# A change to a kernel

A Trainium2 kernel in raw Bass. Each change is traced through the code before it is run; then its result is given, and at the end why.

## The inputs

From the reference program:

~~~python
kernel_name = 'mk_adaln_ffn_d1_seqx_r2_bef02c'
_drawn_inputs = setup_inputs
def setup_inputs(seed: int=0):
    np.random.seed(seed)
    _w = jnp.asarray
    def _rec_inputs():
        import jax
        import jax.numpy as jnp
        _rk = jax.random.key(seed)
        x = -0.000125 + 0.9999 * jax.random.normal(jax.random.fold_in(_rk, 1), (8, 512, 2048), jnp.float32)
        _lenS = 512 - jax.random.randint(jax.random.fold_in(_rk, 7), (8,), 0, max(1, 512 // 4) + 1, jnp.int32)
        _lenS2 = 512 - jax.random.randint(jax.random.fold_in(_rk, 8), (8,), 0, max(1, 512 // 4) + 1, jnp.int32)
        itok_B_3_7 = jax.random.randint(jax.random.fold_in(_rk, 11), (8,), 3, 8, jnp.int32)
        return (x, itok_B_3_7)
    x, itok_B_3_7 = _rec_inputs()
    def _L0_cond_setup():
        import jax, jax.numpy as jnp
        import numpy as np
        RANK = 16
        ALPHA = 16.0
        SCALING = ALPHA / RANK
        N_ADAPTERS = 8
        IN_F = 2048
        OUT_F = 2048
        BATCH = 4
        SEQ = 1024
        key = jax.random.key(seed)
        kx, ka, kb, ki = jax.random.split(key, 4)
        x = jax.random.normal(kx, (BATCH, SEQ, IN_F), dtype=jnp.float32)
        A = jax.random.normal(ka, (N_ADAPTERS, OUT_F, RANK), dtype=jnp.float32) * 0.02
        B = jax.random.normal(kb, (N_ADAPTERS, RANK, IN_F), dtype=jnp.float32) * 0.02
        adapter_ids = jax.random.randint(ki, (BATCH,), 0, N_ADAPTERS, dtype=jnp.int32)
        return {'x': x, 'A': A, 'B': B, 'adapter_ids': adapter_ids}
    _L0_cond_all = _L0_cond_setup()
    _L0_cond_in = {k: v for k, v in _L0_cond_all.items() if k in ('A', 'B')}
    del _L0_cond_all
    def _L0_ffn_setup():
        import jax, jax.numpy as jnp
        import numpy as np
        TOP_K = 2
        SCALING = 32.0 / 64.0
        key = jax.random.key(seed)
        ks = jax.random.split(key, 6)
        Bsz, S, Din, Dout, R, E = (4, 1024, 2048, 2048, 64, 16)
        x = jax.random.normal(ks[0], (Bsz, S, Din), dtype=jnp.float32)
        base_w = jax.random.normal(ks[1], (Dout, Din), dtype=jnp.float32) * 0.02
        base_b = jax.random.normal(ks[2], (Dout,), dtype=jnp.float32) * 0.02
        A = jax.random.normal(ks[3], (R, Din), dtype=jnp.float32) * (1.0 / np.sqrt(Din))
        B = jax.random.normal(ks[4], (E, Dout, R), dtype=jnp.float32) * 0.02
        router_w = jax.random.normal(ks[5], (E, Din), dtype=jnp.float32) * 0.02
        return {'x': x, 'base_w': base_w, 'base_b': base_b, 'A': A, 'B': B, 'router_w': router_w}
    _L0_ffn_all = _L0_ffn_setup()
    _L0_ffn_in = {k: v for k, v in _L0_ffn_all.items() if k in ('base_w', 'base_b', 'A', 'B', 'router_w')}
    del _L0_ffn_all
    return {'x': x, 'itok_B_3_7': itok_B_3_7, 'L0_cond_A': _L0_cond_in['A'], 'L0_cond_B': _L0_cond_in['B'], 'L0_ffn_base_w': _L0_ffn_in['base_w'], 'L0_ffn_base_b': _L0_ffn_in['base_b'], 'L0_ffn_A': _L0_ffn_in['A'], 'L0_ffn_B': _L0_ffn_in['B'], 'L0_ffn_router_w': _L0_ffn_in['router_w']}
def setup_inputs(seed=0):
    import zlib
    import numpy as np
    out = dict(_drawn_inputs(seed))
    spreads = {}
    factors = {'L0_ffn_base_b': 2.768, 'L0_ffn_A': 8.0, 'L0_ffn_B': 8.0, 'L0_ffn_router_w': 8.0}
    for name, (base, spread) in spreads.items():
        noise = np.random.default_rng([zlib.crc32(name.encode()), seed]).standard_normal(out[name].shape)
        drawn = base * np.exp(spread * noise) if base else spread * noise
        out[name] = jnp.asarray(drawn.astype(out[name].dtype))
    for name, factor in factors.items():
        out[name] = (out[name] * factor).astype(out[name].dtype)
    return out
~~~

## The kernel

This version passes the check below. Parts that the changes do not touch are left out, as marked.

~~~python
from contextlib import ExitStack
import concourse.bass as bass
from concourse import mybir
F32 = mybir.dt.float32
F32R = mybir.dt.float32r
I32 = mybir.dt.int32
U32 = mybir.dt.uint32
ALU = mybir.AluOpType
ACT = mybir.ActivationFunctionType
AX = mybir.AxisListType
P = 128
BANK = 512
RING = 4
XRING = 8
def adaln_ffn(nc, x, itok, cond_A, cond_B, base_w, base_b, ffn_A, ffn_B, router_w, out):
    NB, T, D = x.shape
    NAD, _, RK = cond_A.shape
    E, O, R = ffn_B.shape
    NT = T // P
    NC = D // BANK
    KD = D // P
    KC = KD // NC
    OC = O // BANK
    EH = E // 2
    NP = E // 2
    MT = OC * NT
    assert T == BANK and NB * RK == P and NAD * RK == P and 2 * R == P and EH * RK == P and D == O
    W_GROUPS = O // (NT * P)
    NW = W_GROUPS * KD
    TB_R, TB = 2 * RK, 3 * RK
    SQ = 32
    RS = (R + E + SQ - 1) // SQ
    NQ = P // SQ
    XD = D // NQ // 2
    BK = 2 * RK
    ET = BANK // P
    EG = 4
    GROUPS = E // EG * OC
    PER_C = E // EG
    KH = KD // 2
    PIECES = 2 * W_GROUPS
    WB = 4
    x_v = x.rearrange("b (t p) d -> b p t d", p=P)
    out_v = out.rearrange("b (t p) d -> b p t d", p=P)
    w_q = base_w.rearrange("(g t l) (q d) -> g q l t d", t=BANK // SQ, l=SQ, q=NQ)
    bexp_v = ffn_B.rearrange("(i a q) (c p t) r -> c q i p a (t r)", q=2, a=EG, c=OC, t=ET)
    condb_v = cond_B.rearrange("n k d -> (n k) d").rearrange("(t l) (q d) -> q l t d", l=SQ, q=NQ)
    ffna_v = ffn_A.rearrange("(t l) (q d) -> q l t d", l=SQ, q=NQ)
    x_0 = x[0].rearrange("(t l) (q d) -> q l t d", l=SQ, q=NQ)
    x_q = x.rearrange("b (t l) (q g d) -> b g q l t d", l=SQ, q=NQ, g=2)
    condA_q = cond_A.rearrange("n (q a l r) k -> n q l a (r k)", q=NQ, l=SQ, r=2)
    with ExitStack() as ctx:
        def sb(name, shape, dt=F32):
            return ctx.enter_context(nc.sbuf_tensor(name, shape, dt))
        def sem(name):
            return ctx.enter_context(nc.semaphore(name))
        def f32(ap):
            return ap.bitcast(F32)
        g_dram = nc.dram_tensor("g_hilo", (2, P, O), F32, kind="Internal").ap()
        xbuf = [sb(f"xbuf{q}", [P, NT, D]) for q in range(2)]
        xres = xbuf[1]
        xquad = xbuf[0][:, :, :].rearrange("p t d -> p (t d)").rearrange("p (g t d) -> p g t d", g=2, d=XD)
        bexpT = sb("bexpT", [P, OC, NP, BANK])
        with (nc.sbuf_tensor("early", [P, 2, KD // RING, BANK], F32) as early,
              nc.sbuf_tensor("early_u", [P, 2, 2, EG, ET * R], F32) as early_u):
            wT = early[:, 0, :, :]
            e_early = [early_u[:, q, l, :, :] for q, l in ((1, 0), (1, 1), (0, 1))]
            a_t = early[:, 1, :, :].rearrange("p l o -> p (l o)").rearrange("p (s m) -> p s m", s=KD)
        h_r = sb("h_r", [P, 2, 2, 2, BANK], F32R)
        u_r = sb("u_r", [P, 2, 2, 2, T], F32R)
        sbx_r = sb("sbx_r", [P, 2, T], F32R)
        gm_r = sb("gm_r", [P, O], F32R)
        xT = sb("xT", [P, XRING, T])
# ... lines 74 to 97 left out
        def carve(at, n):
            return flat[:, at:at + n]
        conda_q = carve(0, D).rearrange("p (n a f) -> p n a f", n=NAD, f=2 * RK)
        condb_q = carve(D, D).rearrange("p (t d) -> p t d", t=P // SQ)
        ffna_q = carve(2 * D, RS * BANK).rearrange("p (t d) -> p t d", t=RS)
        ffnaT = carve(3 * D, KD * RS * SQ).rearrange("p (s m) -> p s m", s=KD)
        xquad0 = carve(4 * D, 4 * D).rearrange("p (t d) -> p t d", d=BANK)
        e_in = e_early + [xT[:, XRING // 2:XRING // 2 + 2, :].rearrange("p a t -> p (a t)")
                          .rearrange("p (a m) -> p a m", a=EG)]
        w_in = [xbuf[b][:, :, :].rearrange("p t d -> p (t d)").rearrange("p (h t d) -> p h t d", h=2, d=XD)[:, h]
                for b, h in ((1, 0), (1, 1), (0, 0), (0, 1))]
        bias_n = xT[:, XRING // 2:, :].rearrange("p a t -> p (a t)")
        bT_all = xT[:, 0:XRING // 2, :].rearrange("p a t -> p (a t)").rearrange("p (j n k) -> p j n k", n=NAD, k=RK)
        grT = tmp[0:E, :, :].rearrange("e a t -> e (a t)").rearrange("e (b g k) -> e b g k", b=NB, k=RK)
        g_out = [f32(u_r[:, 0, 0, :, :])] * (W_GROUPS - 1) + [tmp[:, :, :]]
        ps = ctx.enter_context(nc.psum_tensor("ps", [P, 8, BANK], F32))
        HB, ACC, MISC, BXB = 2, 4, 6, 7
        s_const, s_idn, s_masks, s_iota = sem("const"), sem("idn"), sem("masks"), sem("iota")
        s_tok, s_conda, s_condb, s_small, s_bias = sem("tok"), sem("conda"), sem("condb"), sem("small"), sem("bias")
        s_load = [sem(f"w_loaded{k}") for k in range(WB)]
        s_ein = [sem(f"expert_in{k}") for k in range(4)]
        s_ef, s_ec = sem("experts_flipped"), sem("experts_copied")
        s_store = [sem(f"store{c}") for c in range(OC)]
        s_xres = [sem(f"xres{c}") for c in range(NC)]
        s_x0 = sem("x0_loaded")
        s_xquad = [sem(f"xquad{g}") for g in range(2)]
        s_gst, s_gm = sem("g_stored"), [sem(f"gm{c}") for c in range(NC)]
        s_biashi, s_biaslo = sem("bias_hi"), sem("bias_lo")
        s_a = sem("a_copied")
        s_wt, s_wmm = sem("w_transposed"), sem("w_used")
        s_ghi, s_glo = sem("g_hi"), sem("g_lo")
        s_fat, s_bT, s_bsel = sem("ffna_transposed"), sem("b_transposed"), sem("b_selected")
        s_sm, s_grs, s_sel, s_table = sem("ga_gr"), sem("gr_copied"), sem("gr_spread"), sem("table_done")
        s_cur = sem("cur")
        s_xe, s_bxq = sem("x_transposed"), sem("bx_products")
# ... lines 133 to 140 left out
        DVE_PER_FRONT = 17
        def need(eng, s, v):
            if v > 0:
                eng.wait_ge(s, v)
        class Batch:
            def __init__(self, n):
                self.n, self.half, self.q = n, n // 2, n % 2
        def batches(step):
            for n in range(NB):
                step(Batch(n), Batch(n + 1) if n + 1 < NB else None)
        def is_last(f):
            return f.n + 1 >= NB
        X_AT = {38 + i: (2 * i, 2 * i + 1) for i in range(8)}
        BX_AFTER = {42: 4, 46: 8}
        SLOT_AT = {47: 8, 49: 9, 52: 10, 54: 11, 56: 12, 59: 13, 61: 14}
        SLOT_LAG = 2
        GA_AFTER, SEL_AFTER = 21, 24
        AT_AT, BT_AT, FA_AT, GA_AT, SEL_AT = 3, 12, 20, 23, 27
        H_AFTER = 61
        E_AT = {18: 0, 21: 1, 24: 2, 27: 3, 31: 4, 35: 5, 39: 6, 43: 7, 48: 8, 52: 9, 55: 10, 59: 11}
        E_LATE = {0: 12, 1: 13, 3: 14, 5: 15}
        E_SLOT = (0, 1, 2, 0, 1, 2, 0, 1, 2, 0, 1, 3, 0, 1, 0, 1)
        E_FIRST, E_FRESH, EIN_AT = 3, 11, 48
        GHI_AT, GLO_AT = 17, 19
        PIECE_AT = {4: 4, 12: 5, 20: 6, 28: 7}
        X0_AT, XRES_AT, XQ_AT = 4, 52, 60
        EB = 0
        def e_where(g):
            return g // PER_C, g // 2 % 2, g % 2
        def e_users(g):
            return [k for k in range(g) if E_SLOT[k] == E_SLOT[g]]
        def e_next(g):
            return [k for k in range(g + 1, GROUPS) if E_SLOT[k] == E_SLOT[g]][:1]
        def load_experts(eng, g):
            c, q, i = e_where(g)
            if e_users(g):
                eng.wait_ge(s_ef, e_users(g)[-1] + 1)
            elif g == E_FRESH:
                eng.wait_ge(s_bxq, KD)
            eng.dma_start(e_in[E_SLOT[g]], bexp_v[c, q, i]).then_inc(s_ein[E_SLOT[g]], 16)
        def load_small(eng, qs):
            for q in qs:
                eng.dma_start(ffna_q[q * SQ:(q + 1) * SQ, 0:R // SQ, :], ffna_v[q]).then_inc(s_small, 16)
                eng.dma_start(ffna_q[q * SQ:q * SQ + E, R // SQ, :], router_w[:, q * BANK:(q + 1) * BANK])\
                   .then_inc(s_small, 16)
        def load_cond_b(eng, qs):
            for q in qs:
                eng.dma_start(condb_q[q * SQ:(q + 1) * SQ], condb_v[q]).then_inc(s_condb, 16)
        T_AT = {m: (2 * m, 2 * m + 1) for m in range(8)}
        BX_BEFORE = {4: range(0, 8), 8: range(8, 16)}
        REFILL_AT = {4: 0, 8: 1}
        H_LO_AT = 1
        BXP_AT = 8
        SPREAD_AT, MAX_AT, EXP_AT, TOP_AT, COMB_AT, COMBK_AT = 9, 9, 9, 10, 11, 12
        CT_AT = UP_AT = {13: 0, 14: 1}
        def load_xquad(eng, b, g, qs):
            for q in qs:
                eng.dma_start(xquad[q * SQ:(q + 1) * SQ, g], x_q[b, g, q]).then_inc(s_xquad[g], 16)
        def load_x0(eng, qs):
            for q in qs:
                eng.dma_start(xquad0[q * SQ:(q + 1) * SQ], x_0[q]).then_inc(s_x0, 16)
        def load_w(eng, n, qs):
            need(eng, s_wt, (n - WB + 1) * KH)
            for q in qs:
                eng.dma_start(w_in[n % WB][q * SQ:(q + 1) * SQ], w_q[n // 2, q, :, :, n % 2 * XD:(n % 2 + 1) * XD])\
                   .then_inc(s_load[n % WB], 16)
        def load_xres(eng, b, c):
            eng.dma_start(xres[:, :, c * BANK:(c + 1) * BANK],
                          x_v[b, :, :, c * BANK:(c + 1) * BANK]).then_inc(s_xres[c], 16)
        def xquad_free(eng, f, g):
            eng.wait_ge(s_xe, f.n * KD + (g + 1) * KD // 2)
        def load_cond_a(eng, ns):
            for n in ns:
                for q in range(NQ):
                    eng.dma_start(conda_q[q * SQ:(q + 1) * SQ, n, :, :], condA_q[n, q]).then_inc(s_conda, 16)
        def adapter(eng, b):
            return eng.value_load(tok[0:1, b:b + 1], min_val=0, max_val=NAD - 1)
        block = ctx.enter_context(nc.Block())
        @block.sync
        def _(sp):
            def store_g(g):
                sp.wait_ge(s_glo, g + 1)
                sp.dma_start(g_dram[:, :, g * BANK:(g + 1) * BANK].rearrange("l p o -> p l o"),
                             g_out[g]).then_inc(s_gst, 16)
            def load_gm(b, c):
                for rep in range(2):
                    for l in range(2):
                        row = (2 * rep + l) * RK
                        sp.dma_start(f32(gm_r[row:row + RK, c * BANK:(c + 1) * BANK]),
                                     g_dram[l, b * RK:(b + 1) * RK, c * BANK:(c + 1) * BANK]).then_inc(s_gm[c], 16)
            load_w(sp, 0, (0, 1))
            for row in (64, 96):
                sp.dma_start(bias_n[row:row + 1, :], base_b.rearrange("(a o) -> a o", a=1)).then_inc(s_bias, 16)
            load_cond_a(sp, range(0, NAD // 2))
            load_w(sp, 1, (0, 1))
            load_cond_b(sp, (0, 1))
            load_experts(sp, 0)
            sp.wait_ge(s_const, 1)
            load_small(sp, (0, 1))
            load_w(sp, 2, (0, 1))
            load_experts(sp, 1)
            load_w(sp, 3, (0, 1))
            load_experts(sp, 2)
            load_w(sp, 4, (0, 1))
            load_x0(sp, (0, 1))
            load_w(sp, 5, (0, 1))
            store_g(0)
            load_w(sp, 6, (0, 1))
            load_w(sp, 7, (0, 1))
            store_g(1)
            sp.wait_ge(s_gst, 32)
            for c in range(2):
                load_gm(0, c)
            sp.wait_ge(s_wt, 6 * KH)
            for c in range(0, OC, 2):
                load_xres(sp, 0, c)
            store_g(2)
            sp.wait_ge(s_wt, 7 * KH)
            load_xquad(sp, 1, 0, (0, 1))
            sp.wait_ge(s_gst, 48)
            load_gm(0, 2)
            sp.wait_ge(s_wt, 8 * KH)
            load_xquad(sp, 1, 1, (0, 1))
            store_g(3)
            sp.wait_ge(s_gst, 64)
            load_gm(0, 3)
            def step(b, f):
                for c in range(OC):
                    if f is None and c == OC - 1:
                        for t in range(NT):
                            sp.wait_ge(s_out, b.n * MT + NT * c + t + 1)
                            sp.dma_start(out_v[b.n, :, t, c * BANK:(c + 1) * BANK],
                                         xres[:, t, c * BANK:(c + 1) * BANK]).then_inc(s_store[c], 16)
                        continue
                    if f is not None and c < 2 and not is_last(f):
# ... lines 276 to 278 left out
                    sp.dma_start(out_v[b.n, :, :, c * BANK:(c + 1) * BANK],
                                 xres[:, :, c * BANK:(c + 1) * BANK]).then_inc(s_store[c], 16)
                    if f is None:
                        continue
# ... lines 283 to 292 left out
                sp.wait_ge(s_store[c], 16 * NB + (16 * (NT - 1) if c == OC - 1 else 0))
        @block.gpsimd
        def _(pool):
            pool.memset(ffna_q[:, R // SQ, :], 0.0).then_inc(s_const, 1)
            pool.wait_ge(s_const, 1)
            pool.memset(ident[:, :], 0.0).then_inc(s_idn, 1)
            pool.wait_ge(s_idn, 1)
            pool.affine_select(out=ident[:, :], in_=ident[:, :], compare_op=ALU.not_equal, fill=1.0, base=0,
                               pattern=[[-1, P]], channel_multiplier=1).then_inc(s_idn, 1)
            fills = [(f32(gm_r[64:P, :]), 0.0), (table[:, :, :], 0.0), (f32(sbx_r[64:P, :, :]), 1.0)]
            pool.wait_ge(s_idn, 2)
            for n, (where, value) in enumerate(fills):
                pool.memset(where, value).then_inc(s_const, 1)
                pool.wait_ge(s_const, n + 2)
            pool.iota(iota_e[:, :], [[1, E]], base=0, channel_multiplier=0,
                      allow_small_or_imprecise_dtypes=True).then_inc(s_iota, 1)
            pool.wait_ge(s_iota, 1)
            pool.wait_ge(s_tok, 16)
            ids = [adapter(pool, b) for b in range(NB)]
            pool.wait_ge(s_bias, 32)
            for n, row in enumerate((64, 96)):
                pool.tensor_copy(gm_r[row:row + 1, :], bias_n[row:row + 1, :]).then_inc(s_biashi, 1)
                pool.wait_ge(s_biashi, n + 1)
            pool.tensor_tensor(gm_r[96:97, :], bias_n[96:97, :], f32(gm_r[96:97, :]), ALU.subtract)\
                .then_inc(s_biaslo, 1)
            pool.wait_ge(s_bT, KC)
            pool.wait_ge(s_biaslo, 1)
            for b in range(NB):
                pool.tensor_copy(bT[:, :, b // 2, b % 2 * RK:(b % 2 + 1) * RK],
                                 bT_all[:, :, bass.ds(ids[b], 1), :].rearrange("p j n k -> p j (n k)"))\
                    .then_inc(s_bsel, 1)
            def front(f):
                pool.wait_ge(s_table, 4)
                need(pool, s_h, (f.n - 1) * 2 * OC)
                need(pool, s_lg, f.n - 1)
                pool.tensor_copy(cur[:, f.q, :], table[:, f.n, :]).then_inc(s_cur, 1)
                pool.wait_ge(s_cur, f.n + 1)
                pool.wait_ge(s_sbhi, f.n + 1)
                pool.tensor_tensor(sbx_r[32:64, f.q, :], bx[32:64, :], f32(sbx_r[32:64, f.q, :]), ALU.subtract)\
                    .then_inc(s_sblo, 1)
                pool.wait_ge(s_sblo, f.n + 1)
                if f.n == 0:
                    pool.wait_ge(s_ef, E_FRESH)
                for h in range(2):
                    pool.wait_ge(s_uhi, f.n * 2 + h + 1)
                    pool.tensor_tensor(u_r[:, f.q, 1, h, :], tmp[:, h, :], f32(u_r[:, f.q, 0, h, :]),
                                       ALU.subtract).then_inc(s_ulo, 1)
            pool.wait_ge(s_biaslo, 1)
            front(Batch(0))
            def step(b, f):
                if f is not None:
                    front(f)
            batches(step)
        @block.scalar
        def _(act):
            def copy(dst, src):
                return act.activation(dst, src, ACT.Copy)
            act.dma_start(tok[:, :], itok.rearrange("(a b) -> a b", a=1)).then_inc(s_tok, 16)
            load_w(act, 0, (2, 3))
            load_cond_a(act, range(NAD // 2, NAD))
            load_w(act, 1, (2, 3))
            load_cond_b(act, (2, 3))
            act.wait_ge(s_const, 1)
            load_small(act, (2, 3))
            load_w(act, 2, (2, 3))
            load_w(act, 3, (2, 3))
            act.wait_ge(s_idn, 2)
            act.activation(mx[:, 0:1], ident[:, 0:1], ACT.Copy)
            def copy_experts(g):
                act.wait_ge(s_ef, g + 1)
                for k in e_next(g):
                    load_experts(act, k)
                for at, there, count in ((0, s_a, NB), (0, s_bT, KC), (1, s_fat, 2), (1, s_sm, 1),
                                         (2, s_xe, KD)):
                    if g == PER_C * at:
                        act.wait_ge(there, count)
                c, q, i = e_where(g)
                src = ps[:, EB:EB + 2, :].rearrange("p b o -> p (b o)")\
                    .rearrange("p (a h m) -> p a m h", a=EG, h=2)
                dst = bexpT[q * R:(q + 1) * R, c, i * EG:(i + 1) * EG, :].rearrange("r a (m h l) -> r l a m h", h=2, l=2)
                for l in range(2):
                    ins = copy(dst[:, l], src[l * R:(l + 1) * R])
                ins.then_inc(s_ec, 1)
            def g_hi(g):
                act.wait_ge(s_wmm, (g + 1) * KD)
                need(act, s_gst, 16 * g)
                if g == W_GROUPS - 1:
                    act.wait_ge(s_ulo, 2)
                copy(g_out[g][:, 0, :].bitcast(F32R), ps[:, ACC + g % 2, :]).then_inc(s_ghi, 1)
            def h_hi(b, c):
                for h in range(2):
                    act.wait_ge(s_h, (b.n * OC + c) * 2 + h + 1)
                    if h == 0:
                        need(act, s_acc, (b.n * OC + c - 1) * NT)
                    copy(h_r[:, c % 2, 0, h, :], ps[:, HB + h, :]).then_inc(s_hhi, 1)
            def slot(f, m, refill=True):
                if refill and m in REFILL_AT and not is_last(f):
                    xquad_free(act, f, REFILL_AT[m])
                    load_xquad(act, f.n + 1, REFILL_AT[m], range(NQ // 2, NQ))
                if m == BXP_AT:
                    act.wait_ge(s_bxq, f.n * KD + KD)
                    if f.n == 1:
                        act.wait_ge(s_gst, 16 * W_GROUPS)
                    need(act, s_ulo, f.n * 2)
                    copy(bxp, ps[:, BXB, :]).then_inc(s_bxp, 1)
                if m == EXP_AT:
                    act.wait_ge(s_lm, f.n + 1)
                    act.activation(ex[:, :, :], ex[:, :, :], ACT.Exp).then_inc(s_exp, 1)
                if m == SPREAD_AT:
                    act.wait_ge(s_rep, f.n + 1)
                    need(act, s_up, f.n * 2)
                    need(act, s_sblo, f.n)
                    copy(bx[:, :], ps[:, BXB, :]).then_inc(s_bx, 1)
                    act.wait_ge(s_bx, f.n + 1)
                    need(act, s_acc, (f.n - 1) * MT)
                    copy(sbx_r[0:64, f.q, :], bx[0:64, :]).then_inc(s_sbhi, 1)
                if m == COMBK_AT:
                    act.wait_ge(s_comb, f.n + 1)
                    for a in range(2):
                        copy(combk[:, 2 * a:2 * a + 2].rearrange("p t e k -> p (t e) k"),
                             comb[:, 2 * a:2 * a + 2].rearrange("p t e -> p (t e)").unsqueeze(2)
                             .to_broadcast([P, 2 * E, RK])).then_inc(s_combk, 1)
                if m in UP_AT:
                    h = UP_AT[m]
                    act.wait_ge(s_up, f.n * 2 + h + 1)
                    if f.n == 1:
                        act.wait_ge(s_ef, GROUPS)
                    copy(u_r[:, f.q, 0, h, :], tmp[:, h, :]).then_inc(s_uhi, 1)
            first = Batch(0)
            for n in range(NW):
                if n in PIECE_AT:
                    load_w(act, PIECE_AT[n], (2, 3))
                if n == X0_AT:
                    load_x0(act, (2, 3))
                if n == EIN_AT:
                    load_experts(act, E_FRESH)
                if n == XRES_AT:
                    act.wait_ge(s_wt, 6 * KH)
                    for c in range(1, OC, 2):
                        load_xres(act, 0, c)
                if n == XQ_AT:
                    act.wait_ge(s_wt, 7 * KH)
                    load_xquad(act, 1, 0, (2, 3))
                if n == NW - 1:
                    act.wait_ge(s_wt, NW)
                    load_xquad(act, 1, 1, (2, 3))
                if n >= GHI_AT and n % KD == GHI_AT % KD:
                    g_hi(n // KD - 1)
                if n in E_AT:
                    copy_experts(E_AT[n])
                if n in SLOT_AT:
                    if SLOT_AT[n] in UP_AT:
                        act.wait_ge(s_gst, 16 * (W_GROUPS - 1))
                    slot(first, SLOT_AT[n], False)
            g_hi(W_GROUPS - 1)
            act.wait_ge(s_wmm, NW)
            h_hi(first, 0)
            def step(b, f):
                for c in range(OC):
                    for t in range(NT):
                        if t == H_LO_AT:
                            if c < OC - 1:
                                h_hi(b, c + 1)
                            elif f is not None:
                                h_hi(f, 0)
                        if b.n == 0 and c * NT + t in E_LATE:
                            copy_experts(E_LATE[c * NT + t])
                        if f is not None:
                            slot(f, c * NT + t)
            batches(step)
        @block.vector
        def _(dve):
# ... lines 465 to 475 left out
            def take_a():
                dve.wait_ge(s_conda, 16 * NAD * NQ)
                for b in range(NB):
                    dve.tensor_copy(a_t[:, :, b * RK:(b + 1) * RK].rearrange("p (a r) k -> p a r k", r=2),
                                    conda_q[:, bass.ds(ids[b], 1), :, :]
                                    .rearrange("p n a (r k) -> p (n a) r k", r=2)).then_inc(s_a, 1)
            def ffna_transposes():
                dve.wait_ge(s_small, 2 * NQ * 16)
                by_r = ffna_q.rearrange("p t (a l r) -> p r a t l", l=SQ, r=2)
                to_r = ffnaT.rearrange("p (a r) (t l) -> p r a t l", r=2, l=SQ)
                for r in range(2):
                    dve.transpose(to_r[:, r], by_r[:, r]).then_inc(s_fat, 1)
            def w_transpose(n):
                g, s = n // KD, n % KD
                piece = n // KH
                if n % KH == 0:
                    dve.wait_ge(s_load[piece % WB], (piece // WB + 1) * NQ * 16)
                need(dve, s_wmm, n - RING + 1)
                if n == 0:
                    dve.wait_ge(s_const, 1)
                src = w_in[piece % WB].rearrange("p t (a l r) -> p a r t l", l=SQ, r=2)[:, n % KH // 2, n % 2]
                dve.transpose(wT[:, n % RING, :].rearrange("p (t l) -> p t l", l=SQ), src).then_inc(s_wt, 1)
            def b_transposes():
                dve.wait_ge(s_condb, 16 * NQ)
                for i in range(KC):
                    dve.transpose(bT_all[:, 4 * i:4 * i + 4, :, :].rearrange("p j n k -> p j (n k)")
                                  .rearrange("p j (t l) -> p j t l", l=SQ),
                                  condb_q[:, :, i * P:(i + 1) * P].rearrange("p t (j l) -> p j t l", l=SQ))\
                       .then_inc(s_bT, 1)
            def take_ga():
                dve.wait_ge(s_const, 3)
                dve.wait_ge(s_sm, 1)
                ga = ps[:, MISC, 0:P].rearrange("p (b k) -> p b k", b=NB)
# ... lines 509 to 513 left out
            def take_sel():
# ... lines 515 to 517 left out
                for q in range(2):
                    dve.tensor_scalar(to_q[:, q], by_q[:, q], mask[:, q:q + 1], None, ALU.mult)\
                       .then_inc(s_table, 1)
            def g_lo(g):
                dve.wait_ge(s_ghi, g + 1)
                dve.tensor_tensor(g_out[g][:, 1, :].bitcast(F32R), ps[:, ACC + g % 2, :], g_out[g][:, 0, :],
                                  ALU.subtract).then_inc(s_glo, 1)
            def h_lo(b, c):
                for h in range(2):
# ... lines 527 to 529 left out
            def x_transpose(f, j):
                g, i = j // (KD // 2), j % (KD // 2)
                if f.n == 0:
                    src = xquad0[:, :, j * SQ:(j + 1) * SQ]
                    if j == 0:
                        dve.wait_ge(s_x0, NQ * 16)
                else:
                    src = xquad[:, g, :, i * SQ:(i + 1) * SQ]
                    if i == 0:
                        dve.wait_ge(s_xquad[g], f.n * NQ * 16)
                if j == 0:
                    need(dve, s_ct, f.n * 2)
                if f.n == 1 and j == XRING // 2:
                    dve.wait_ge(s_ef, E_FRESH + 1)
                need(dve, s_bxq, f.n * KD + j - XRING + 1)
                dve.transpose(xT[:, j % XRING, :].rearrange("p (t l) -> p t l", l=SQ), src).then_inc(s_xe, 1)
            def slot(f, m, x_too=True):
                base = f.n * DVE_PER_FRONT
                at = {MAX_AT: 0, TOP_AT: 1, COMB_AT: 10}.get(m, 0)
                count = [at]
                def link(ins):
                    count[0] += 1
                    return ins.then_inc(s_dve, 1)
                def after(n=None):
                    dve.wait_ge(s_dve, base + (count[0] if n is None else n))
                def wide(ap):
                    return ap.unsqueeze(2).to_broadcast([P, NT, E])
                for j in T_AT.get(m, ()) if x_too else ():
                    x_transpose(f, j)
                if m == MAX_AT:
                    dve.wait_ge(s_lg, f.n + 1)
                    lg = ps[:, MISC, 0:NT * E].rearrange("p (t e) -> p t e", t=NT)
                    link(dve.tensor_reduce(mx[:, :], lg, AX.X, ALU.max))
                    after()
                    dve.tensor_tensor(ex[:, :, :], lg, wide(mx[:, :]), ALU.subtract).then_inc(s_lm, 1)
                if m == TOP_AT:
                    dve.wait_ge(s_exp, f.n + 1)
                    link(dve.tensor_reduce(ssum[:, :], ex[:, :, :], AX.X, ALU.add))
                    after()
                    link(dve.reciprocal(rs[:, :], ssum[:, :]))
                    after()
                    link(dve.tensor_tensor(ex[:, :, :], ex[:, :, :], wide(rs[:, :]), ALU.mult))
                    after()
                    dve.sem_inc(s_gate, 1)
                    for t in range(NT):
                        link(dve.max(top[:, t, :], ex[:, t, :]))
                    after()
                    dve.sem_inc(s_gate, 1)
                    for t in range(NT):
                        ins = dve.max_index(topi[:, t, :], top[:, t, :], ex[:, t, :])
                        if t == NT - 1:
                            link(ins)
                    link(dve.scalar_tensor_tensor(out=rs[:, :], in0=top[:, :, 0], scalar=1e-6, in1=top[:, :, 1],
                                                  op0=ALU.add, op1=ALU.add))
                if m == COMB_AT:
                    after()
                    link(dve.reciprocal(ssum[:, :], rs[:, :]))
                    link(dve.tensor_copy(topf[:, :, :], topi[:, :, 0:2]))
                    after()
                    link(dve.tensor_tensor(wt2[:, :, :], top[:, :, 0:2],
                                           ssum[:, :].unsqueeze(2).to_broadcast([P, NT, 2]), ALU.mult))
                    iota_w = iota_e[:, :].unsqueeze(1).to_broadcast([P, NT, E])
                    for k in range(2):
                        link(dve.tensor_tensor(sel[:, :, k, :], iota_w, wide(topf[:, :, k]), ALU.is_equal))
                    after()
                    for k in range(2):
                        link(dve.tensor_tensor(sel[:, :, k, :], sel[:, :, k, :], wide(wt2[:, :, k]), ALU.mult))
                    after()
                    dve.tensor_tensor(comb[:, :, :], sel[:, :, 0, :], sel[:, :, 1, :], ALU.add).then_inc(s_comb, 1)
                if m in UP_AT:
                    h = UP_AT[m]
                    dve.wait_ge(s_ct, f.n * 2 + h + 1)
                    dve.wait_ge(s_bx, f.n + 1)
                    need(dve, s_ulo, f.n * 2 - 2 + h + 1)
                    dve.tensor_tensor(tmp[:, h, :], ps[:, (MISC, BXB)[h], :], bx[:, :], ALU.mult).then_inc(s_up, 1)
            first = Batch(0)
            for n in range(NW):
# ... lines 607 to 615 left out
                if n == SEL_AT:
                    take_sel()
                for j in X_AT.get(n, ()):
                    if j == 0:
                        dve.wait_ge(s_bsel, NB)
                    if j == XRING // 2:
                        dve.wait_ge(s_biaslo, 1)
                    x_transpose(first, j)
                if n >= GLO_AT and n % KD == GLO_AT % KD:
                    g_lo(n // KD - 1)
                if n - SLOT_LAG in SLOT_AT:
                    slot(first, SLOT_AT[n - SLOT_LAG], False)
            g_lo(W_GROUPS - 1)
            h_lo(first, 0)
            def step(b, f):
                for c in range(OC):
                    for t in range(NT):
                        m = c * NT + t
                        if t == H_LO_AT:
                            if c < OC - 1:
                                h_lo(b, c + 1)
                            elif f is not None:
                                h_lo(f, 0)
                        if f is not None and m == MT - 1:
                            slot(f, m)
                        dve.wait_ge(s_acc, b.n * MT + m + 1)
                        if t == 0:
                            dve.wait_ge(s_xres[c], b.n * 16 + 16)
                        xs = xres[:, t, c * BANK:(c + 1) * BANK]
                        dve.tensor_tensor(xs, ps[:, ACC + t % 2, :], xs, ALU.add).then_inc(s_out, 1)
                        if f is not None and m < MT - 1:
                            slot(f, m)
            batches(step)
        @block.tensor
        def _(pe):
            pe.wait_ge(s_idn, 2)
            def flip(bank, at, src, n=P):
                return pe.transpose(ps[:, bank, at:at + n], src, ident[0:n, 0:n])
            def w_product(n):
                g, s = n // KD, n % KD
                if n == 0:
                    pe.wait_ge(s_a, NB)
                if s == 0:
                    need(pe, s_glo, g - 1)
                pe.wait_ge(s_wt, n + 1)
                pe.matmul(ps[:, ACC + g % 2, :], a_t[:, s, :], wT[:, n % RING, :], start=(s == 0),
                          stop=(s == KD - 1)).then_inc(s_wmm, 1)
            def expert_flips(g):
                pe.wait_ge(s_ein[E_SLOT[g]], 16 * (len(e_users(g)) + 1))
                need(pe, s_ec, g)
                for k in range(2 * EG):
                    ins = flip(EB + k // 4, k % 4 * P, e_in[E_SLOT[g]][:, k // 2, k % 2 * P:(k % 2 + 1) * P])
                ins.then_inc(s_ef, 1)
            def ga_products():
                pe.wait_ge(s_fat, 2)
# ... lines 671 to 708 left out
            def bx_products(f, m):
                for j in BX_BEFORE.get(m, ()):
                    if j == 0:
                        need(pe, s_up, f.n * 2)
                        pe.wait_ge(s_bsel, NB)
                    pe.wait_ge(s_xe, f.n * KD + j + 1)
                    at = j % NQ * SQ
                    pe.matmul(ps[at:at + BK, BXB, :], bT[:, j, f.half, :], xT[:, j % XRING, :],
                              start=(j < NQ), stop=(j >= KD - NQ)).then_inc(s_bxq, 1)
            def slot(f, m):
                if m == SPREAD_AT:
                    pe.wait_ge(s_bxp, f.n + 1)
                    pe.wait_ge(s_cur, f.n + 1)
                    for t in range(NT):
                        ins = pe.matmul(ps[:, MISC, t * E:(t + 1) * E], bxp[:, t * P:(t + 1) * P],
                                        cur[:, f.q, TB_R:TB_R + E], start=True, stop=True)
                    ins.then_inc(s_lg, 1)
                    pe.matmul(ps[:, BXB, :], spread[:, f.q, :], bxp,
                              start=True, stop=True).then_inc(s_rep, 1)
                if m in CT_AT:
                    h = CT_AT[m]
                    pe.wait_ge(s_combk, f.n * 2 + 2)
                    if h == 1:
                        pe.wait_ge(s_bx, f.n + 1)
                    for t in range(NT):
                        w = combk[:, t, h * EH:(h + 1) * EH, :].rearrange("p e k -> p (e k)")
                        ins = flip((MISC, BXB)[h], t * P, w)
                    ins.then_inc(s_ct, 1)
            pe.wait_ge(s_masks, 4)
            first = Batch(0)
            for n in range(NW):
# ... lines 740 to 750 left out
                if n == H_AFTER:
                    h_products(first, 0)
            pe.wait_ge(s_glo, W_GROUPS)
            def step(b, f):
                for c in range(OC):
                    if c < OC - 1:
                        h_products(b, c + 1)
                    elif f is not None:
                        h_products(f, 0)
                    if f is not None:
                        bx_products(f, c * NT)
                    for t in range(NT):
                        tile_products(b, c, t)
                        if b.n == 0 and c * NT + t in E_LATE:
                            expert_flips(E_LATE[c * NT + t])
                        if f is not None:
                            slot(f, c * NT + t)
            batches(step)
_INS = ["x", "itok_B_3_7", "L0_cond_A", "L0_cond_B", "L0_ffn_base_w", "L0_ffn_base_b", "L0_ffn_A", "L0_ffn_B",
        "L0_ffn_router_w"]
def kernel(**inputs):
# ... lines 772 to 776 left out
    for name in _INS:
        a = np.ascontiguousarray(inputs[name])
        arrays[f"in_{name}"] = a
        args.append(nc.dram_tensor(f"in_{name}", a.shape, mybir.dt.from_np(a.dtype), kind="ExternalInput").ap())
    shape = inputs["x"].shape
    args.append(nc.dram_tensor("out_0", shape, F32, kind="ExternalOutput").ap())
# ... lines 783 to 786 left out
~~~

## The check

Each version is built for the chip and then run in the instruction-level simulator with its race detector on. The run must end, and the outputs must be finite and agree with the reference within bounds. A version can fail by a data race, a semaphore race, a deadlock, NaN or inf, wrong values, a read of memory that it has not written, or a refusal by the build. The simulator fills memory that was never written with NaN and refuses most reads of bytes that still belong to an earlier tile.

## Change 1, to the kernel above

~~~diff
--- before.py
+++ after.py
@@ -10,7 +10,7 @@
 AX = mybir.AxisListType
 P = 128
 BANK = 512
-RING = 4
+RING = 8
 XRING = 8
 def adaln_ffn(nc, x, itok, cond_A, cond_B, base_w, base_b, ffn_A, ffn_B, router_w, out):
     NB, T, D = x.shape
@@ -26,7 +26,8 @@
     MT = OC * NT
     assert T == BANK and NB * RK == P and NAD * RK == P and 2 * R == P and EH * RK == P and D == O
     W_GROUPS = O // (NT * P)
-    NW = W_GROUPS * KD
+    PIECES = 2 * W_GROUPS
+    NW = PIECES * KD
     TB_R, TB = 2 * RK, 3 * RK
     SQ = 32
     RS = (R + E + SQ - 1) // SQ
@@ -37,12 +38,11 @@
     EG = 4
     GROUPS = E // EG * OC
     PER_C = E // EG
-    KH = KD // 2
-    PIECES = 2 * W_GROUPS
     WB = 4
+    WN = BANK // 2
     x_v = x.rearrange("b (t p) d -> b p t d", p=P)
     out_v = out.rearrange("b (t p) d -> b p t d", p=P)
-    w_q = base_w.rearrange("(g t l) (q d) -> g q l t d", t=BANK // SQ, l=SQ, q=NQ)
+    w_q = base_w.rearrange("(g t l) (q d) -> g q l t d", t=WN // SQ, l=SQ, q=NQ)
     bexp_v = ffn_B.rearrange("(i a q) (c p t) r -> c q i p a (t r)", q=2, a=EG, c=OC, t=ET)
     condb_v = cond_B.rearrange("n k d -> (n k) d").rearrange("(t l) (q d) -> q l t d", l=SQ, q=NQ)
     ffna_v = ffn_A.rearrange("(t l) (q d) -> q l t d", l=SQ, q=NQ)
@@ -61,7 +61,7 @@
         xres = xbuf[1]
         xquad = xbuf[0][:, :, :].rearrange("p t d -> p (t d)").rearrange("p (g t d) -> p g t d", g=2, d=XD)
         bexpT = sb("bexpT", [P, OC, NP, BANK])
-        with (nc.sbuf_tensor("early", [P, 2, KD // RING, BANK], F32) as early,
+        with (nc.sbuf_tensor("early", [P, 2, RING, WN], F32) as early,
               nc.sbuf_tensor("early_u", [P, 2, 2, EG, ET * R], F32) as early_u):
             wT = early[:, 0, :, :]
             e_early = [early_u[:, q, l, :, :] for q, l in ((1, 0), (1, 1), (0, 1))]
@@ -104,7 +104,7 @@
         xquad0 = carve(4 * D, 4 * D).rearrange("p (t d) -> p t d", d=BANK)
         e_in = e_early + [xT[:, XRING // 2:XRING // 2 + 2, :].rearrange("p a t -> p (a t)")
                           .rearrange("p (a m) -> p a m", a=EG)]
-        w_in = [xbuf[b][:, :, :].rearrange("p t d -> p (t d)").rearrange("p (h t d) -> p h t d", h=2, d=XD)[:, h]
+        w_in = [xbuf[b][:, :, :].rearrange("p t d -> p (t d)").rearrange("p (h t d) -> p h t d", h=2, d=BANK)[:, h]
                 for b, h in ((1, 0), (1, 1), (0, 0), (0, 1))]
         bias_n = xT[:, XRING // 2:, :].rearrange("p a t -> p (a t)")
         bT_all = xT[:, 0:XRING // 2, :].rearrange("p a t -> p (a t)").rearrange("p (j n k) -> p j n k", n=NAD, k=RK)
@@ -114,12 +114,12 @@
         HB, ACC, MISC, BXB = 2, 4, 6, 7
         s_const, s_idn, s_masks, s_iota = sem("const"), sem("idn"), sem("masks"), sem("iota")
         s_tok, s_conda, s_condb, s_small, s_bias = sem("tok"), sem("conda"), sem("condb"), sem("small"), sem("bias")
-        s_load = [sem(f"w_loaded{k}") for k in range(WB)]
+        s_load = [[sem(f"w_loaded{k}_half{h}") for k in range(WB)] for h in range(2)]
         s_ein = [sem(f"expert_in{k}") for k in range(4)]
         s_ef, s_ec = sem("experts_flipped"), sem("experts_copied")
         s_store = [sem(f"store{c}") for c in range(OC)]
         s_xres = [sem(f"xres{c}") for c in range(NC)]
-        s_x0 = sem("x0_loaded")
+        s_x0 = [sem(f"x0_loaded_half{h}") for h in range(2)]
         s_xquad = [sem(f"xquad{g}") for g in range(2)]
         s_gst, s_gm = sem("g_stored"), [sem(f"gm{c}") for c in range(NC)]
         s_biashi, s_biaslo = sem("bias_hi"), sem("bias_lo")
@@ -150,20 +150,19 @@
                 step(Batch(n), Batch(n + 1) if n + 1 < NB else None)
         def is_last(f):
             return f.n + 1 >= NB
-        X_AT = {38 + i: (2 * i, 2 * i + 1) for i in range(8)}
-        BX_AFTER = {42: 4, 46: 8}
-        SLOT_AT = {47: 8, 49: 9, 52: 10, 54: 11, 56: 12, 59: 13, 61: 14}
-        SLOT_LAG = 2
-        GA_AFTER, SEL_AFTER = 21, 24
-        AT_AT, BT_AT, FA_AT, GA_AT, SEL_AT = 3, 12, 20, 23, 27
-        H_AFTER = 61
-        E_AT = {18: 0, 21: 1, 24: 2, 27: 3, 31: 4, 35: 5, 39: 6, 43: 7, 48: 8, 52: 9, 55: 10, 59: 11}
-        E_LATE = {0: 12, 1: 13, 3: 14, 5: 15}
-        E_SLOT = (0, 1, 2, 0, 1, 2, 0, 1, 2, 0, 1, 3, 0, 1, 0, 1)
-        E_FIRST, E_FRESH, EIN_AT = 3, 11, 48
-        GHI_AT, GLO_AT = 17, 19
-        PIECE_AT = {4: 4, 12: 5, 20: 6, 28: 7}
-        X0_AT, XRES_AT, XQ_AT = 4, 52, 60
+        X_AT = {80 + 2 * i: (2 * i, 2 * i + 1) for i in range(8)}
+        BX_AFTER = {88: 4, 96: 8}
+        SLOT_AT = {98: 8, 102: 9, 107: 10, 110: 11, 113: 12, 118: 13, 122: 14}
+        SLOT_LAG = 4
+        GA_AFTER, SEL_AFTER = 42, 48
+        AT_AT, BT_AT, FA_AT, GA_AT, SEL_AT = 6, 24, 40, 46, 54
+        H_AFTER = 122
+        E_AT = {12: 0, 20: 1, 30: 2, 38: 3, 50: 4, 58: 5, 66: 6, 74: 7, 97: 8, 104: 9, 111: 10, 119: 11}
+        E_LATE = {0: 12, 1: 13, 2: 14, 5: 15}
+        E_SLOT = (0, 1, 2, 0, 1, 2, 0, 1, 2, 0, 1, 3, 0, 1, 3, 0)
+        E_FIRST, E_FRESH, EIN_AT = 3, 11, 98
+        GHI_AT, GLO_AT = 34, 38
+        XRES_AT, XQ_AT = 104, 120
         EB = 0
         def e_where(g):
             return g // PER_C, g // 2 % 2, g % 2
@@ -198,12 +197,11 @@
                 eng.dma_start(xquad[q * SQ:(q + 1) * SQ, g], x_q[b, g, q]).then_inc(s_xquad[g], 16)
         def load_x0(eng, qs):
             for q in qs:
-                eng.dma_start(xquad0[q * SQ:(q + 1) * SQ], x_0[q]).then_inc(s_x0, 16)
+                eng.dma_start(xquad0[q * SQ:(q + 1) * SQ], x_0[q]).then_inc(s_x0[q // 2], 16)
         def load_w(eng, n, qs):
-            need(eng, s_wt, (n - WB + 1) * KH)
+            need(eng, s_wt, (n - WB + 1) * KD)
             for q in qs:
-                eng.dma_start(w_in[n % WB][q * SQ:(q + 1) * SQ], w_q[n // 2, q, :, :, n % 2 * XD:(n % 2 + 1) * XD])\
-                   .then_inc(s_load[n % WB], 16)
+                eng.dma_start(w_in[n % WB][q * SQ:(q + 1) * SQ], w_q[n, q]).then_inc(s_load[q // 2][n % WB], 16)
         def load_xres(eng, b, c):
             eng.dma_start(xres[:, :, c * BANK:(c + 1) * BANK],
                           x_v[b, :, :, c * BANK:(c + 1) * BANK]).then_inc(s_xres[c], 16)
@@ -232,18 +230,9 @@
             for row in (64, 96):
                 sp.dma_start(bias_n[row:row + 1, :], base_b.rearrange("(a o) -> a o", a=1)).then_inc(s_bias, 16)
             load_cond_a(sp, range(0, NAD // 2))
-            load_w(sp, 1, (0, 1))
-            load_cond_b(sp, (0, 1))
-            load_experts(sp, 0)
-            sp.wait_ge(s_const, 1)
-            load_small(sp, (0, 1))
-            load_w(sp, 2, (0, 1))
-            load_experts(sp, 1)
-            load_w(sp, 3, (0, 1))
-            load_experts(sp, 2)
-            load_w(sp, 4, (0, 1))
+            for n in range(1, 6):
+                load_w(sp, n, (0, 1))
             load_x0(sp, (0, 1))
-            load_w(sp, 5, (0, 1))
             store_g(0)
             load_w(sp, 6, (0, 1))
             load_w(sp, 7, (0, 1))
@@ -251,15 +240,15 @@
             sp.wait_ge(s_gst, 32)
             for c in range(2):
                 load_gm(0, c)
-            sp.wait_ge(s_wt, 6 * KH)
+            sp.wait_ge(s_wt, 6 * KD)
             for c in range(0, OC, 2):
                 load_xres(sp, 0, c)
             store_g(2)
-            sp.wait_ge(s_wt, 7 * KH)
+            sp.wait_ge(s_wt, 7 * KD)
             load_xquad(sp, 1, 0, (0, 1))
             sp.wait_ge(s_gst, 48)
             load_gm(0, 2)
-            sp.wait_ge(s_wt, 8 * KH)
+            sp.wait_ge(s_wt, 8 * KD)
             load_xquad(sp, 1, 1, (0, 1))
             store_g(3)
             sp.wait_ge(s_gst, 64)
@@ -293,12 +282,14 @@
                 sp.wait_ge(s_store[c], 16 * NB + (16 * (NT - 1) if c == OC - 1 else 0))
         @block.gpsimd
         def _(pool):
+            load_w(pool, 0, (2, 3))
             pool.memset(ffna_q[:, R // SQ, :], 0.0).then_inc(s_const, 1)
             pool.wait_ge(s_const, 1)
             pool.memset(ident[:, :], 0.0).then_inc(s_idn, 1)
             pool.wait_ge(s_idn, 1)
             pool.affine_select(out=ident[:, :], in_=ident[:, :], compare_op=ALU.not_equal, fill=1.0, base=0,
                                pattern=[[-1, P]], channel_multiplier=1).then_inc(s_idn, 1)
+            load_w(pool, 1, (2, 3))
             fills = [(f32(gm_r[64:P, :]), 0.0), (table[:, :, :], 0.0), (f32(sbx_r[64:P, :, :]), 1.0)]
             pool.wait_ge(s_idn, 2)
             for n, (where, value) in enumerate(fills):
@@ -309,18 +300,25 @@
             pool.wait_ge(s_iota, 1)
             pool.wait_ge(s_tok, 16)
             ids = [adapter(pool, b) for b in range(NB)]
+            load_w(pool, 2, (2, 3))
+            load_w(pool, 3, (2, 3))
             pool.wait_ge(s_bias, 32)
             for n, row in enumerate((64, 96)):
                 pool.tensor_copy(gm_r[row:row + 1, :], bias_n[row:row + 1, :]).then_inc(s_biashi, 1)
                 pool.wait_ge(s_biashi, n + 1)
             pool.tensor_tensor(gm_r[96:97, :], bias_n[96:97, :], f32(gm_r[96:97, :]), ALU.subtract)\
                 .then_inc(s_biaslo, 1)
+            load_w(pool, 4, (2, 3))
             pool.wait_ge(s_bT, KC)
             pool.wait_ge(s_biaslo, 1)
             for b in range(NB):
                 pool.tensor_copy(bT[:, :, b // 2, b % 2 * RK:(b % 2 + 1) * RK],
                                  bT_all[:, :, bass.ds(ids[b], 1), :].rearrange("p j n k -> p j (n k)"))\
                     .then_inc(s_bsel, 1)
+            load_w(pool, 5, (2, 3))
+            load_x0(pool, (2, 3))
+            for n in range(6, PIECES):
+                load_w(pool, n, (2, 3))
             def front(f):
                 pool.wait_ge(s_table, 4)
                 need(pool, s_h, (f.n - 1) * 2 * OC)
@@ -348,14 +346,13 @@
             def copy(dst, src):
                 return act.activation(dst, src, ACT.Copy)
             act.dma_start(tok[:, :], itok.rearrange("(a b) -> a b", a=1)).then_inc(s_tok, 16)
-            load_w(act, 0, (2, 3))
             load_cond_a(act, range(NAD // 2, NAD))
-            load_w(act, 1, (2, 3))
-            load_cond_b(act, (2, 3))
+            load_cond_b(act, range(NQ))
             act.wait_ge(s_const, 1)
-            load_small(act, (2, 3))
-            load_w(act, 2, (2, 3))
-            load_w(act, 3, (2, 3))
+            load_experts(act, 0)
+            load_small(act, range(NQ))
+            for g in range(1, E_FIRST):
+                load_experts(act, g)
             act.wait_ge(s_idn, 2)
             act.activation(mx[:, 0:1], ident[:, 0:1], ACT.Copy)
             def copy_experts(g):
@@ -374,7 +371,7 @@
                     ins = copy(dst[:, l], src[l * R:(l + 1) * R])
                 ins.then_inc(s_ec, 1)
             def g_hi(g):
-                act.wait_ge(s_wmm, (g + 1) * KD)
+                act.wait_ge(s_wmm, (g + 1) * 2 * KD)
                 need(act, s_gst, 16 * g)
                 if g == W_GROUPS - 1:
                     act.wait_ge(s_ulo, 2)
@@ -420,24 +417,20 @@
                     copy(u_r[:, f.q, 0, h, :], tmp[:, h, :]).then_inc(s_uhi, 1)
             first = Batch(0)
             for n in range(NW):
-                if n in PIECE_AT:
-                    load_w(act, PIECE_AT[n], (2, 3))
-                if n == X0_AT:
-                    load_x0(act, (2, 3))
                 if n == EIN_AT:
                     load_experts(act, E_FRESH)
                 if n == XRES_AT:
-                    act.wait_ge(s_wt, 6 * KH)
+                    act.wait_ge(s_wt, 6 * KD)
                     for c in range(1, OC, 2):
                         load_xres(act, 0, c)
                 if n == XQ_AT:
-                    act.wait_ge(s_wt, 7 * KH)
+                    act.wait_ge(s_wt, 7 * KD)
                     load_xquad(act, 1, 0, (2, 3))
                 if n == NW - 1:
                     act.wait_ge(s_wt, NW)
                     load_xquad(act, 1, 1, (2, 3))
-                if n >= GHI_AT and n % KD == GHI_AT % KD:
-                    g_hi(n // KD - 1)
+                if n >= GHI_AT and n % (2 * KD) == GHI_AT % (2 * KD):
+                    g_hi(n // (2 * KD) - 1)
                 if n in E_AT:
                     copy_experts(E_AT[n])
                 if n in SLOT_AT:
@@ -487,13 +480,13 @@
                     dve.transpose(to_r[:, r], by_r[:, r]).then_inc(s_fat, 1)
             def w_transpose(n):
                 g, s = n // KD, n % KD
-                piece = n // KH
-                if n % KH == 0:
-                    dve.wait_ge(s_load[piece % WB], (piece // WB + 1) * NQ * 16)
+                if s == 0:
+                    for half in range(2):
+                        dve.wait_ge(s_load[half][g % WB], (g // WB + 1) * NQ // 2 * 16)
                 need(dve, s_wmm, n - RING + 1)
                 if n == 0:
                     dve.wait_ge(s_const, 1)
-                src = w_in[piece % WB].rearrange("p t (a l r) -> p a r t l", l=SQ, r=2)[:, n % KH // 2, n % 2]
+                src = w_in[g % WB].rearrange("p t (a l r) -> p a r t l", l=SQ, r=2)[:, s // 2, s % 2]
                 dve.transpose(wT[:, n % RING, :].rearrange("p (t l) -> p t l", l=SQ), src).then_inc(s_wt, 1)
             def b_transposes():
                 dve.wait_ge(s_condb, 16 * NQ)
@@ -532,7 +525,8 @@
                 if f.n == 0:
                     src = xquad0[:, :, j * SQ:(j + 1) * SQ]
                     if j == 0:
-                        dve.wait_ge(s_x0, NQ * 16)
+                        for half in range(2):
+                            dve.wait_ge(s_x0[half], NQ // 2 * 16)
                 else:
                     src = xquad[:, g, :, i * SQ:(i + 1) * SQ]
                     if i == 0:
@@ -540,7 +534,7 @@
                 if j == 0:
                     need(dve, s_ct, f.n * 2)
                 if f.n == 1 and j == XRING // 2:
-                    dve.wait_ge(s_ef, E_FRESH + 1)
+                    dve.wait_ge(s_ef, max(g for g in range(GROUPS) if E_SLOT[g] == E_SLOT[E_FRESH]) + 1)
                 need(dve, s_bxq, f.n * KD + j - XRING + 1)
                 dve.transpose(xT[:, j % XRING, :].rearrange("p (t l) -> p t l", l=SQ), src).then_inc(s_xe, 1)
             def slot(f, m, x_too=True):
@@ -621,8 +615,8 @@
                     if j == XRING // 2:
                         dve.wait_ge(s_biaslo, 1)
                     x_transpose(first, j)
-                if n >= GLO_AT and n % KD == GLO_AT % KD:
-                    g_lo(n // KD - 1)
+                if n >= GLO_AT and n % (2 * KD) == GLO_AT % (2 * KD):
+                    g_lo(n // (2 * KD) - 1)
                 if n - SLOT_LAG in SLOT_AT:
                     slot(first, SLOT_AT[n - SLOT_LAG], False)
             g_lo(W_GROUPS - 1)
@@ -656,10 +650,10 @@
                 if n == 0:
                     pe.wait_ge(s_a, NB)
                 if s == 0:
-                    need(pe, s_glo, g - 1)
+                    need(pe, s_glo, g // 2 - 1)
                 pe.wait_ge(s_wt, n + 1)
-                pe.matmul(ps[:, ACC + g % 2, :], a_t[:, s, :], wT[:, n % RING, :], start=(s == 0),
-                          stop=(s == KD - 1)).then_inc(s_wmm, 1)
+                pe.matmul(ps[:, ACC + g // 2 % 2, g % 2 * WN:(g % 2 + 1) * WN], a_t[:, s, :], wT[:, n % RING, :],
+                          start=(s == 0), stop=(s == KD - 1)).then_inc(s_wmm, 1)
             def expert_flips(g):
                 pe.wait_ge(s_ein[E_SLOT[g]], 16 * (len(e_users(g)) + 1))
                 need(pe, s_ec, g)
~~~

### Trace

1. The diff in order.
- RING 4→8. PIECES moves up, and NW = PIECES·KD = 128. KH is dropped and WN = 256 is added.
- `w_q` uses t=8. `early` becomes [P,2,8,256]. `w_in` uses d=512.
- `s_load` and `s_x0` are split by partition half.
- The schedule tables are rescaled, with new `E_SLOT` and `E_LATE`. `load_x0` and `load_w` follow the new pieces and semaphores.
- Sync: loads are thinned and KH becomes KD.
- GpSimd: it takes halves (2,3) of `load_w` and `load_x0`.
- Scalar: it takes all of cond_B, the small loads and the experts. `g_hi` counts change.
- Vector: `w_transpose`, the `s_x0` waits, the slot-3 wait and the `g_lo` times change.
- Tensor: `w_product` writes half a bank.

2. Shapes. `base_w` (2048, 2048) gives g=8, t=8, l=32, q=4, d=512, so `w_q[n, q]` is [32,8,512]. `w_in` splits 8192 floats into h=2, t=8, d=512, and a 32-row slice is [32,8,512]. They match. `early` holds 2·8·256 = 4096 floats, as 2·4·512 did, so `a_t` (2048 = 16·128) and the overlay are unchanged in size.

3. Does the contraction order still agree? `src` is `[:, s // 2, s % 2]` with a=8, r=2, so after the 32×32 blocks partition q·32+l holds d = q·512+64a+2l+r, with s = 2a+r. `condA_q` lays out (q a l r) the same way and `take_a` writes s=(a r). For n=37: g=2, s=5, a=2, r=1 on both sides. The output column is t·32+l inside piece g, and the product goes to bank ACC+g//2%2 at offset (g%2)·256. Columns and contraction both agree.

4. PSUM: does the second piece's `start=(s == 0)` damage the first half? The Trainium skill's PSUM page says first_mm clears the bank's written bits, not data. Piece 0's 16 products precede piece 1 on the in-order TensorE, and none touches columns 0:256 afterwards. The data stays. Piece 4 returns to bank ACC: `need(pe, s_glo, g // 2 - 1)` asks for 1, after group 0's hi and lo reads. `g_hi(0)` waits `s_wmm` 32, and `g_hi(3)` waits 128. No bank is read while it is written.

5. Ring of 8: `need(dve, s_wmm, n - RING + 1)` for n=8 asks 1, for n=127 asks 120; slot n%8 is free each time. `h_r` overlays `wT`, and Scalar waits `s_wmm` NW=128 before the first hi write.

6. Weight loads. `need(eng, s_wt, (n - WB + 1) * KD)`: piece 4 asks 16, piece 7 asks 64, exactly the previous user of the slot. Each half semaphore gets 2·16 per piece; `(g // WB + 1) * NQ // 2 * 16` gives 32, then 64. Only Sync increments half 0 and only GpSimd half 1, and the next use follows `s_wt`, so no other increment can fill a wait. xres loads wait 96 (pieces 4 and 5, xbuf[1]); xquad halves wait 112 and 128 (pieces 6 and 7). Each matches its region.

7. `s_x0`: two DMAs per half, waited at 32 each. `xquad0` is carved at 4D..8D, past ffnaT's end at 3D+1536. `copy_experts(8)` waits `s_xe` 16 before the third column block.

8. Moved Scalar loads. cond_B gives 4·16=64 against `16 * NQ`. Small gives 8·16=128 against `2 * NQ * 16`. `act.wait_ge(s_const, 1)` still precedes the router rows over the memset. Experts 0, 1, 2 fill separate early slots.

9. Could the early expert copies deadlock? Scalar at n=12 runs `copy_experts(0)`, which issues load 3 and then waits `s_bT` 4. The Vector engine supplies that at n=24. The caller lines on Tensor are left out; if `E_AT` drives the flips, `expert_flips(1)` at n=20 stops for `s_ec` 1 with at least 20 products done. `w_transpose(24)` needs 17. The Vector engine therefore reaches 24 and the chain moves. `take_a` at n=6 lies within the eight transposes that need no product.

10. GpSimd: does a `load_w` wait hold work others need? Pieces 0..3 have no wait. Piece 4 asks `s_wt` 16, reachable with pieces 0 and `s_a`. `s_bT` comes at n=24, from piece 1 already issued. Piece 5 asks 32, 6 asks 48, 7 asks 64; the first reader of `s_bsel` is at n=80. `front` starts after `s_wt` 64 and is first needed by Tensor at 102. No cycle arises.

11. Late front. Scalar slot 9 at n=102 waits `s_lm`, made by the Vector engine at 106; `w_transpose(106)` needs `s_wmm` 99, present before Tensor's slot at 102. Slot 12 at 113 waits for COMB at 114, needing 107. Slot 13 at 118 waits for 122, needing 115; slot 14 at 122 waits for 126, needing 119. Flips 9, 10, 11 at 104, 111, 119 need copies 8, 9, 10 from 97, 104, 111. Each is earlier in Scalar's order than any of its blocks. `g_hi` runs at 34, 66, 98 and `g_lo` at 38, 70, 102 for groups 0, 1, 2.

12. First x products: j=0..7 transpose at n=80..86 and are consumed after 88; j=8 needs `s_bxq` 2, available at 88. The second set ends at 94, consumed after 96. `EIN_AT` 98 waits `s_bxq` 16, so expert 11 does not overwrite live `xT`.

13. New slot order. Slot 0: 0,3,6,9,12,15; slot 1: 1,4,7,10,13; slot 2: 2,5,8; slot 3: 11,14. Load 14 is issued in `copy_experts(11)` after `s_ef` 12, and its flip waits `s_ein[3]` 32. Flip 15 waits 6·16=96 on slot 0. GpSimd overwrites slot 2 after `s_ef` 11, past flip 8; slots 0 and 1 are overwritten after `s_ef` GROUPS.

14. Does slot 3 collide with batch 1's `xT[4]`? The Vector wait is now `max(...)+1` = 15, covering flip 14. Batch 1 reaches j=4 at m=2, after adding output tile 2. Tensor issues tile 2, then `expert_flips(14)`, needing `s_ec` 14 from Scalar's m=1. Scalar at m=1 needs only h products and flip 13, neither behind the Vector's m=2 block. `bx_products` for batch 1 starts at m=4. The wait is met.

15. `tile_products`, `h_products`, `take_ga` and `sel_products` are partly left out; nothing is concluded from them. GA/SEL timing in print (40, 42, 46, 48, 54) stays in dependency order within the ring lead.

16. Weighing: no fault was found in bytes, counts or order. The riskiest new access is expert 14 landing in `xT[:, 4:6]`, closed by the `s_ef` 15 wait in `x_transpose`. The next is the shared ACC bank, closed by the in-order groups and `s_glo`. The remaining risk is in unseen lines. A pass is forecast.

Verdict before the run: it passes the check (chance of passing: 84 in 100).

### Result

The version passed the check. It also gave the right result on a Trainium2 chip.

## Why change 1 passed

A near version failed with a data race:

~~~text
RaceCondition: Single-core race (core 0)
READ(xT) without proper synchronization with prior op WRITE(xT) which is DVE instruction #207, but this READ is only synchronized with DVE instructions through #198.
Prior Instruction I-1684 : DVE StreamTranspose wait:S[bx_products]>=13 out=[dt.float32@xT_set+2048:[[4096, 128], [1, 512]]] in=[dt.float32@xbuf0_set+128:[[8192, 128], [256, 16], [1, 32]]]  update:S[x_transposed]++1
[cut]
~~~

From that version to this one:

~~~diff
--- before.py
+++ after.py
@@ -535,5 +535,5 @@
                     need(dve, s_ct, f.n * 2)
                 if f.n == 1 and j == XRING // 2:
-                    dve.wait_ge(s_ef, E_FRESH + 1)
+                    dve.wait_ge(s_ef, max(g for g in range(GROUPS) if E_SLOT[g] == E_SLOT[E_FRESH]) + 1)
                 need(dve, s_bxq, f.n * KD + j - XRING + 1)
                 dve.transpose(xT[:, j % XRING, :].rearrange("p (t l) -> p t l", l=SQ), src).then_inc(s_xe, 1)
~~~

The easiest place to break is expert slot 3, which aliases `xT[:, XRING // 2:XRING // 2 + 2, :]`. The new `E_SLOT` gives that slot to group 14 as well as group 11. `copy_experts(11)` issues load 14, and `E_LATE` flips it at tile 2 of batch 0. At that same tile the Vector engine starts batch 1's transposes j=4 and 5 into the same bytes.

The line that keeps it right is `dve.wait_ge(s_ef, max(g for g in range(GROUPS) if E_SLOT[g] == E_SLOT[E_FRESH]) + 1)`, which waits for 15 flips. The near version differs only there: `E_FRESH + 1` is 12, which covers flip 11 alone.

Its message names a Vector transpose into `xT_set+2048`, which is 4·512, from `xbuf0_set+128`, with `S[bx_products]>=13`. For batch 1, j=4, the code gives 16+4−8+1 = 13. The reader is not named; likely it is flip 14.

The passing kernel used slot 3 once, so 12 was enough there. The longer wait does not deadlock: flip 14 follows tile 2 and needs `s_ec` 14, whose copy 13 Scalar makes at tile 1. The rule comes from the code and the message: an engine's overwrite of a buffer that another engine reads must be ordered after every read of the old contents, here up to flip 14.

The trace in hindsight. The forecast was right. Steps 13 and 14 decided it: slot 3 holds 11 and 14, and the wait is 15.

Step 12 is false in "j=8 needs `s_bxq` 2": 0+8−8+1 is 1, and j=9 needs 2.

Step 11 is false in "Each is earlier in Scalar's order than any of its blocks". Copies 9 and 10, at 104 and 111, come after slot 9's wait for `s_lm` at 102. That wait still ends: its producer at 106 needs 99 products and `s_lg` 1 from Tensor's slot 9, and slot 9's printed waits (`s_bxp`, `s_cur`) do not need those copies.

Steps 9, 11 and 12 lean on left-out Tensor and Vector loop lines for where flips, slots and products fall. The pass settles those doubts for the simulator; the reported chip run gave the right result.

To carry over. When a slot table gives an aliased buffer another user, recheck every wait that guards the buffer's later overwrite: it must count the last user, and that user's read must not depend on the waiting engine's later work.
